# A change to a kernel

A Trainium2 kernel in raw Bass. Each change is traced through the code before it is run; then its result is given, and at the end why.

## The inputs

From the reference program:

~~~python
kernel_name = 'mk_gnn_resnorm_d2_gnn_r32_e8f6f0'
~~~

The reference program's inputs, by name, type and shape:

~~~text
x: float32 [512, 256]
src: int32 [16384]
dst: int32 [16384]
edge_attr_512: float32 [16384, 512]
L0_gnn_m0_w: float32 [512, 256]
L0_gnn_m0_b: float32 [256]
L0_gnn_m1_w: float32 [256, 256]
L0_gnn_m1_b: float32 [256]
L0_gnn_m2_w: float32 [256, 256]
L0_gnn_m2_b: float32 [256]
L0_gnn_d0_w: float32 [256, 1024]
L0_gnn_d0_b: float32 [1024]
L0_gnn_d1_w: float32 [1024, 1024]
L0_gnn_d1_b: float32 [1024]
L0_gnn_d2_w: float32 [1024, 256]
L0_gnn_d2_b: float32 [256]
L0_gnn_ln1_g: float32 [256]
L0_gnn_ln1_b: float32 [256]
L0_gnn_ln2_g: float32 [256]
L0_gnn_ln2_b: float32 [256]
L1_gnn_Wq: float32 [256, 256]
L1_gnn_Wk: float32 [256, 256]
L1_gnn_Wv: float32 [256, 256]
L1_gnn_O_w: float32 [256, 256]
L1_gnn_O_b: float32 [256]
L1_gnn_ln1_w: float32 [256]
L1_gnn_ln1_b: float32 [256]
L1_gnn_f1_w: float32 [256, 512]
L1_gnn_f1_b: float32 [512]
L1_gnn_f2_w: float32 [512, 256]
L1_gnn_f2_b: float32 [256]
L1_gnn_ln2_w: float32 [256]
L1_gnn_ln2_b: float32 [256]
L1_gnn_gru_w_ih: float32 [256, 768]
L1_gnn_gru_w_hh: float32 [256, 768]
L1_gnn_gru_b_ih: float32 [768]
L1_gnn_gru_b_hh: float32 [768]
~~~

## The kernel

This version passes the check below. Parts that the changes do not touch are left out, as marked.

~~~python
from contextlib import ExitStack
import concourse.bass as bass
from concourse import mybir
F32 = mybir.dt.float32
F32R = mybir.dt.float32r
BF16 = mybir.dt.bfloat16
FP16 = mybir.dt.float16
I32 = mybir.dt.int32
ALU = mybir.AluOpType
ACT = mybir.ActivationFunctionType
AX_X = mybir.AxisListType.X
P = 128
N = 512
H = 256
E = 16384
EIN = 512
D = 1024
HEADS = 8
DH = H // HEADS
BLK = 512
TB = BLK // P
NBLK = E // BLK
KE = EIN // P
KH = H // P
KD = D // P
NC = N // P
LN_EPS = 1e-5
PACK_BITS = 12
DIRECT = (NBLK - 2, NBLK - 1)
SORT_BLOCKS = (4,) * 6 + (3,) * 2
SORTS = len(SORT_BLOCKS)
SORT_FIRST = tuple(sum(SORT_BLOCKS[:s]) for s in range(SORTS))
COLS_SORT = max(SORT_BLOCKS) * TB
TILES = COLS_SORT + NC - 1
CHUNK = 5
SORT_TILES = tuple(n * TB + NC - 1 for n in SORT_BLOCKS)
CHUNKS = [(s, c, min(CHUNK, SORT_TILES[s] - c * CHUNK)) for s in range(SORTS) for c in range(-(-SORT_TILES[s] // CHUNK))]
NQ = len(CHUNKS)
COUNT_AFTER = (6, 13, 20, 26)
COUNTS = len(COUNT_AFTER) + 1
ROW = H + 3
RSQRT_SEED = 0x5F3759DF - (1 << 22)
COLS = {}
_at = 0
for _name, _n in (("m0_b", KH), ("m1_b", KH), ("ln1_g", KH), ("ln1_b", KH), ("d0_b", KD), ("d1_b", KD),
                  ("t_ln1_w", KH), ("t_ln1_b", KH), ("f1_b", 4), ("t_ln2_w", KH), ("t_ln2_b", KH)):
    COLS[_name] = (_at, _n)
    _at += _n
NCOLS = _at
ROWS = {}
_at = 0
for _name, _n in (("ln1_g", H), ("ln1_b", H), ("d2_b", H), ("ln2_g", H), ("ln2_b", H), ("O_b", H),
                  ("t_ln1_w", H), ("t_ln1_b", H), ("f2_b", H), ("t_ln2_w", H), ("t_ln2_b", H),
                  ("b_ih", 3 * H), ("b_hh", 3 * H)):
    ROWS[_name] = (_at, _n)
    _at += _n
NROWS = _at
def gnn_kernel(nc, x_rows_d, edges_d, src_d, dst_d, w0_d, w1_d, w2_d, m2b_d, cols_d, rows_d, d0_d, d1_d, d2_d,
               wqk_d, wv_d, wo_d, f1_d, f2_d, wih_d, whh_d, out_d):
    ctx = ExitStack()
    with ctx:
        mem = [ctx]
        def sb(name, shape, dt=F32):
            return mem[0].enter_context(nc.sbuf_tensor(name, shape, dt))
        def sem(name):
            return ctx.enter_context(nc.semaphore(name))
        x_rows = sb("x_rows", [P, NC, H])
        cols = sb("cols", [P, NCOLS])
        d0_w = sb("d0_w", [P, KH, D])
        count = sb("count", [P, NC, N])
        ident = sb("ident", [P, P])
        place_mem = ExitStack()
        mem[0] = place_mem
        iota_i = sb("iota_i", [P, N], I32)
        src_i = sb("src_i", [P, E // P], I32)
        dst_i = sb("dst_i", [P, E // P], I32)
        part_i = sb("part_i", [P, 4, E // P], I32)
        group_hot = sb("group_hot", [P, NC, SORTS, 2 * COLS_SORT - 1], BF16)
        before_me = sb("before_me", [P, P], BF16)
        all_ones = sb("all_ones", [P, P], BF16)
        group_n = sb("group_n", [P, NC, SORTS])
        group_i = sb("group_i", [P, NC, SORTS], I32)
        group_at = sb("group_at", [P, NC, SORTS])
        sort_row = sb("sort_row", [P, SORTS])
# ... lines 85 to 99 left out
        mem[0] = edge_mem
        w_hi_free = sb("w_hi_free", [P, (KE + 2 * KH) * H], I32)
        w_lo = sb("w_lo", [P, (KE + 2 * KH) * H], F32R)
        m2b = sb("m2b", [P, H])
# ... lines 104 to 117 left out
        m2 = sb("m2", [P, 2, TB, ROW])
        sorted_raw = sb("sorted_raw", [P, 2, CHUNK, ROW])
        sorted_hi = sb("sorted_hi", [P, 2, CHUNK, H], F32R)
        sorted_lo = sb("sorted_lo", [P, 2, CHUNK, H], F32R)
        src_hot = sb("src_hot", [P, 2, CHUNK, P], F32R)
        pack_hot = sb("pack_hot", [P, 2, CHUNK, 2 * P], F32R)
        iota = sb("iota", [P, N], FP16)
        no_edge = sb("no_edge", [P, ROW])
        edge_id = sb("edge_id", [P, E // P, ROW - H])
        no_weight = sb("no_weight", [P, P], FP16)
        tile_group = sb("tile_group", [P, SORTS, TB, CHUNK], I32)
        place = sb("place", [P, SORTS * COLS_SORT], I32)
        direct_src = sb("direct_src", [P, len(DIRECT) * TB])
        packed, packed_last = (w_raw[:, at:at + 2 * N].bitcast(I32).rearrange("p (r n) -> p r n", r=2) for at in (0, 2 * N))
        def flat(x, par):
            return x[:, par].rearrange("p k e -> p (k e)")
        HALF_X = KE * BLK // 2
        direct_hot = [flat(x_hi, 0), flat(x_free, 1)]
        direct_pack = [flat(x_lo, 0)[:, i * HALF_X:(i + 1) * HALF_X] for i in range(2)]
        direct_hi = [flat(x_free, 0)[:, 0:HALF_X], flat(x_hi, 1)[:, 0:HALF_X]]
        direct_lo = [flat(x_free, 0)[:, HALF_X:], flat(x_hi, 1)[:, HALF_X:]]
        direct_hot = [x.rearrange("p (t n) -> p t n", t=TB) for x in direct_hot]
        direct_pack, direct_hi, direct_lo = ([x.rearrange("p (t n) -> p t n", t=TB) for x in xs]
                                             for xs in (direct_pack, direct_hi, direct_lo))
        part, part_late = w_raw[:, 2 * N:3 * N].bitcast(I32), w_hi_free[:, 0:N]
        edge_mem.close()
        node_mem = ExitStack()
        mem[0] = node_mem
        rows = sb("rows", [P, NROWS])
        res = sb("res", [P, NC, H])
        hat = sb("hat", [P, NC, H])
        stats = sb("stats", [P, NC, 6])
        mean_var = sb("mean_var", [P, NC, 2])
        half_var = sb("half_var", [P, NC])
        rstd = sb("rstd", [P, NC])
        sq = sb("sq", [P, NC])
        h_rows = sb("h_rows", [P, NC, H])
        skip = sb("skip", [P, NC, H])
        skip2 = sb("skip2", [P, NC, H])
        xp = sb("xp", [P, NC, H])
        act_T = sb("act_T", [P, KH, N])
        bias_sum = sb("bias_sum", [P, 2, H])
        node_mlp_mem = ExitStack()
        mem[0] = node_mlp_mem
        d_T = sb("d_T", [P, 4, N])
        d0_hi = sb("d0_hi", [P, KD, N], F32R)
        d0_lo = sb("d0_lo", [P, KD, N], F32R)
        d1_hi = sb("d1_hi", [P, KD, N], F32R)
        d1_lo = sb("d1_lo", [P, KD, N], F32R)
        d1w_hi = sb("d1w_hi", [P, 2, KD, P], F32R)
        d1w_lo = sb("d1w_lo", [P, 2, KD, P], F32R)
        d2w_hi = sb("d2w_hi", [P, KD, H], F32R)
        d2w_lo = sb("d2w_lo", [P, KD, H], F32R)
        d2_w = d0_w[:].rearrange("p k (j n) -> p (k j) n", n=H)
        node_mlp_mem.close()
        second_mem = ExitStack()
        mem[0] = second_mem
        prod2 = sb("prod2", [P, HEADS * HEADS * DH])
        wqk = sb("wqk", [P, KH, 2 * H])
        wv = sb("wv", [P, KH, H])
        wo = sb("wo", [P, KH, H])
        f1_w = sb("f1_w", [P, KH, 2 * H])
        f2_w = sb("f2_w", [P, 4, H])
        w_ih = sb("w_ih", [P, KH, 3 * H])
        w_hh = sb("w_hh", [P, KH, 3 * H])
        w_rz = sb("w_rz", [P, KH, 2 * H])
        qk_rows = sb("qk_rows", [P, NC, 2 * H])
        v_rows = sb("v_rows", [P, NC, H])
        prod01 = sb("prod01", [P, 2, HEADS * HEADS * DH])
# ... lines 187 to 204 left out
        ps = ctx.enter_context(nc.psum_tensor("ps", [P, 8, 512], F32))
        SUM, CNT = 4, 6
        group_sum = ps[:, SUM:SUM + 2].rearrange("p b (h f) -> p (b h) f", h=2)
        group_cnt = ps[:, CNT:CNT + 2].rearrange("p b (h n) -> p (b h) n", h=2)
        sorted_d = nc.dram_tensor("sorted_rows", (SORTS * TILES * P, ROW), F32, kind="Internal").ap()
        SCORE_BANK, OUT_BANK = (2, 6, 2), (0, 1, 3)
        D0_BANK = (4, 6, 7, 5)
        GRU_BANKS = (0, 4, 6, 0)
        NODE_HALF = (range(0, NC // 2), range(NC // 2, NC))
        NH = N // 2
        HALF = (slice(0, NH), slice(NH, N))
        def col(name, i):
            at, _ = COLS[name]
            return cols[:, at + i:at + i + 1]
        def span(name):
            at, size = ROWS[name]
            return at, at + size
        def row(name, lo=0, n=None):
            at, size = ROWS[name]
            return rows[:, at + lo:at + lo + (n or size)]
        def product_rows(c):
            return ps[:, 4 + c, 0:H]
        def sum_rows(c):
            return group_sum[:, c]
        def turned_bank(half, k):
            return ps[:, 2 + half, k * NH:(k + 1) * NH]
        def row_half(r):
            return r.rearrange("p (a f) -> p a f", a=1).to_broadcast([P, NC // 2, H])
        def bias_row(i):
            return bias_sum[:, i]
        def row_all(name):
            return row(name).rearrange("p (a f) -> p a f", a=1).to_broadcast([P, NC, H])
# ... lines 237 to 243 left out
        ident_zero, ident_ready = sem("ident_zero"), sem("ident_ready")
        w_hi_done, w_split = sem("w_hi_done"), sem("w_split")
        idx_step, group_ready, ranked, placed = sem("idx_step"), sem("group_ready"), sem("ranked"), sem("placed")
        x_hi_done, x_lo_done = sem("x_hi_done"), sem("x_lo_done")
        l0_done, l1_done, l2_done = sem("l0_done"), sem("l1_done"), sem("l2_done")
        gelu0, gelu1, gelu2 = sem("gelu0"), sem("gelu1"), sem("gelu2")
        gelu0_hi, gelu1_hi = sem("gelu0_hi"), sem("gelu1_hi")
        lo0_done, lo1_done = sem("lo0_done"), sem("lo1_done")
        m2_biased, ids_in = sem("m2_biased"), sem("ids_in")
        filled = [sem(f"filled{s}") for s in range(SORTS)]
        scattered = [sem("scattered0"), sem("scattered1")]
        reloaded = [sem("reloaded0"), sem("reloaded1")]
        sorted_hi_done, sorted_ready, sorted_summed = sem("sorted_hi_done"), sem("sorted_ready"), sem("sorted_summed")
        direct_split, direct_hot_done, direct_summed = sem("direct_split"), sem("direct_hot_done"), sem("direct_summed")
        count_out, count_step = sem("count_out"), sem("count_step")
        hat_ready, hat_turned, act_ready = sem("hat_ready"), sem("hat_turned"), sem("act_ready")
        skip_ready = sem("skip_ready")
        d0_done, d1_done, d2_done = sem("d0_done"), sem("d1_done"), sem("d2_done")
        gelu_out, gelu_split = sem("gelu_out"), sem("gelu_split")
        d1w_hi_done, d1w_split = sem("d1w_hi_done"), sem("d1w_split")
        d2w_hi_done, d2w_split = sem("d2w_hi_done"), sem("d2w_split")
        qkv_done, qkv_out = sem("qkv_done"), sem("qkv_out")
        scores_ready, exp_done = sem("scores_ready"), sem("exp_done")
        prod_ready, prod_summed = sem("prod_ready"), sem("prod_summed")
        x1_out, x1_ready, gathered = sem("x1_out"), sem("x1_ready"), sem("gathered")
        rz_weights = sem("rz_weights")
        wqk_ready = sem("wqk_ready")
        bias_sums, b_hi_done, b_split = sem("bias_sums"), sem("b_hi_done"), sem("b_split")
        o_done, f1_done, f1_relu, f2_done = sem("o_done"), sem("f1_done"), sem("f1_relu"), sem("f2_done")
        gru_done, rz_sig = sem("gru_done"), sem("rz_sig")
        cand_ready, cand_tanh = sem("cand_ready"), sem("cand_tanh")
        out_ready, out_stored = sem("out_ready"), sem("out_stored")
        dve_step = sem("dve_step")
        W = [slice(g * KH * H, (g + 1) * KH * H) for g in range(4)]
        K_HALF = (slice(0, KE // 2), slice(KE // 2, KE))
        block = ctx.enter_context(nc.Block())
        def wait(eng, s, value):
            if not isinstance(value, int) or value > 0:
                eng.wait_ge(s, value)
        LAG_PREP, LAG_SUM = 5, 6
        COUNTS_OUT_AT = tuple(q + LAG_SUM + 1 for q in COUNT_AFTER[:-1])
        def bank_x(b):
            return 2 + b % 2
        def bank_y(b):
            return 3 - b % 2
        def last_of_sort(q):
            return q + 1 == NQ or CHUNKS[q + 1][0] != CHUNKS[q][0]
        def place_of(b, t):
            sort = max(s for s in range(SORTS) if SORT_FIRST[s] <= b)
            return sort * COLS_SORT + (b - SORT_FIRST[sort]) * TB + t
        @block.sync
        def _(sp):
            def load_x(b):
                wait(sp, x_lo_done, 2 * (b - 1))
                sp.dma_start(x_raw[:, b % 2].rearrange("p k e -> p (k e)"), edges_d[b]).then_inc(x_loaded[b % 2], 16)
            def fill(s):
                rows_s = sorted_d[s * TILES * P:(s * TILES + SORT_TILES[s]) * P].rearrange("(t p) f -> p t f", p=P)
                all_rows = no_edge[:].rearrange("p (a f) -> p a f", a=1).to_broadcast([P, SORT_TILES[s], ROW])
                sp.dma_start(rows_s, all_rows).then_inc(filled[s], 16)
            def reload(q):
                sort, c, n = CHUNKS[q]
                if c == 0:
                    past = SORT_FIRST[sort] + SORT_BLOCKS[sort]
                    for par in range(2):
                        sp.wait_ge(scattered[par], 64 * ((past + 1 - par) // 2))
                if q >= 2:
                    sp.wait_ge(sorted_ready, q - 1)
                at = (sort * TILES + CHUNK * c) * P
                sp.dma_start(sorted_raw[:, q % 2, 0:n], sorted_d[at:at + n * P].rearrange("(t p) f -> p t f", p=P)
                             ).then_inc(reloaded[q % 2], 16)
            for g, (ws, ks) in enumerate(zip(W[:2], K_HALF)):
                sp.dma_start(w_raw[:, ws], w0_d[:, ws]).then_inc(w_loaded[g], 16)
                sp.dma_start(x_raw[:, 0, ks].rearrange("p k e -> p (k e)"),
                             edges_d[0][:, ks.start * BLK:ks.stop * BLK]).then_inc(x0_loaded[g], 16)
            sp.dma_start(w_raw[:, W[2]], w1_d).then_inc(w_loaded[2], 16)
            sp.dma_start(w_raw[:, W[3]], w2_d).then_inc(w_loaded[3], 16)
            load_x(1)
            load_x(2)
            sp.wait_ge(consts, 1)
            fill(0)
            for b in range(NBLK):
                if b + 3 < NBLK:
                    load_x(b + 3)
                if b % 4 == 1 and b // 4 + 1 < SORTS:
                    fill(b // 4 + 1)
                if b == NBLK - 6:
                    sp.dma_start(x_rows[:].rearrange("p c f -> p (c f)"), x_rows_d).then_inc(early_loaded, 16)
                    sp.dma_start(d0_w[:].rearrange("p a b -> p (a b)"), d0_d).then_inc(early_loaded, 16)
                    sp.wait_ge(placed, 1)
                    sp.dma_start(d1_w[:].rearrange("p a b -> p (a b)"), d1_d).then_inc(early_loaded, 16)
                if b >= LAG_PREP - 1:
                    reload(b - LAG_PREP + 1)
            for q in range(NBLK - LAG_PREP + 1, NQ):
                reload(q)
            sp.wait_ge(direct_summed, len(DIRECT))
            sp.wait_ge(count_step, 1 + 4 * COUNTS)
            sp.dma_start(rows[:], rows_d.to_broadcast([P, NROWS])).then_inc(rows_loaded, 16)
            sp.wait_ge(d0_done, 2 * KD)
            sp.dma_start(d2_w, d2_d.rearrange("p (a b) -> p a b", b=H)).then_inc(d2_loaded, 16)
            sp.wait_ge(d1_done, KD)
            for dst, src in ((wqk, wqk_d), (wv, wv_d), (w_ih, wih_d), (w_hh, whh_d), (wo, wo_d), (f1_w, f1_d), (f2_w, f2_d)):
                sp.dma_start(dst[:].rearrange("p a b -> p (a b)"), src).then_inc(second_loaded, 16)
            for c in range(NC):
                sp.wait_ge(out_ready, c + 1)
                sp.dma_start(out_d[c], hat[:, c]).then_inc(out_stored, 16)
            sp.wait_ge(out_stored, 16 * NC)
        SECOND = 16 * 7
        @block.gpsimd
        def _(pool):
            pool.iota(iota_i[:], [[1, N]], base=0, channel_multiplier=0)
            pool.memset(group_hot[:], 0.0)
            pool.memset(no_edge[:], -1.0).then_inc(consts, 1)
            pool.memset(all_ones[:], 1.0).then_inc(ident_zero, 1)
            pool.memset(no_weight[:], 0.0)
            pool.memset(ident[:], 0.0).then_inc(ident_zero, 1)
            pool.wait_ge(ident_zero, 2)
            pool.affine_select(out=before_me[:], in_=all_ones[:], compare_op=ALU.is_gt, fill=0.0, base=0,
                               pattern=[[1, P]], channel_multiplier=-1)
            pool.affine_select(out=ident[:], in_=ident[:], compare_op=ALU.not_equal, fill=1.0, base=0,
                               pattern=[[-1, P]], channel_multiplier=1).then_inc(ident_ready, 1)
            pool.iota(sort_row[:], [[TILES * P, SORTS]], base=0, channel_multiplier=0,
                      allow_small_or_imprecise_dtypes=True)
            pool.iota(tile_no[:], [[0, SORTS], [CHUNK, TB], [1, CHUNK]], base=0, channel_multiplier=0,
                      allow_small_or_imprecise_dtypes=True).then_inc(consts, 1)
            pool.memset(count[:], 0.0).then_inc(count_step, 1)
            for b in range(DIRECT[0]):
                if b >= 2:
                    pool.wait_ge(scattered[b % 2], 64 * (b // 2))
                if b == 0:
                    pool.wait_ge(placed, 1)
                pool.tensor_copy(m2[:, b % 2, :, H:ROW], edge_id[:, b * TB:(b + 1) * TB]).then_inc(ids_in, 1)
                if b in SORT_FIRST:
                    pool.wait_ge(filled[SORT_FIRST.index(b)], 16)
                pool.wait_ge(ids_in, b + 1)
                for t in range(TB):
                    pool.wait_ge(gelu2, 2 * b + t // 2 + 1)
                    at = place_of(b, t)
                    pool.indirect_dma_start(out=sorted_d, out_offset=bass.IndirectOffsetOnAxis(ap=place[:, at:at + 1], axis=0),
                                            in_=m2[:, b % 2, t], in_offset=None).then_inc(scattered[b % 2], 16)
            pool.wait_ge(rows_loaded, 16)
            for i, (norm_bias, bias) in enumerate((("ln1_b", "d2_b"), ("t_ln1_b", "f2_b"))):
                pool.tensor_tensor(bias_sum[:, i], row(norm_bias), row(bias), ALU.add).then_inc(bias_sums, 2)
            pool.wait_ge(second_loaded, SECOND)
            pool.tensor_tensor(w_rz[:], w_ih[:, :, 0:2 * H], w_hh[:, :, 0:2 * H], ALU.add).then_inc(rz_weights, 1)
            one = slice(0, 1)
            ih, hh = rows[one, slice(*span("b_ih"))], rows[one, slice(*span("b_hh"))]
            pool.tensor_tensor(b_gru[one, 0:2 * H], ih[:, 0:2 * H], hh[:, 0:2 * H], ALU.add).then_inc(bias_sums, 1)
            pool.tensor_copy(b_gru[one, 2 * H:3 * H], ih[:, 2 * H:3 * H]).then_inc(bias_sums, 1)
            pool.tensor_copy(b_gru[one, 3 * H:4 * H], hh[:, 2 * H:3 * H]).then_inc(bias_sums, 1)
        @block.scalar
        def _(act):
            act.dma_start(src_i[:], src_d).then_inc(idx_loaded, 16)
            act.dma_start(dst_i[:], dst_d).then_inc(idx_loaded, 16)
            act.dma_start(cols[:], cols_d).then_inc(cols_loaded, 16)
            act.dma_start(m2b[:], m2b_d[:, 0:H].to_broadcast([P, H])).then_inc(m2b_loaded, 16)
            def round_x(b):
                for h in range(2):
                    if h == 0:
                        act.wait_ge(x_loaded[b % 2], 16 * ((b + 1) // 2))
                        wait(act, l0_done, 2 * (b - 1))
                    nc.scalar.activation(x_hi[:, b % 2, K_HALF[h]], x_raw[:, b % 2, K_HALF[h]],
                                         ACT.Copy).then_inc(x_hi_done, 1)
            def gelu(done, out_hi, bank, bias, rest_done, rests, hi_signal, signal, b, m):
                act.wait_ge(done, 2 * b + m + 1)
                nc.scalar.activation(out_hi[:, m], ps[:, bank], ACT.Gelu, bias=col(bias, m)).then_inc(hi_signal, 1)
                wait(act, rest_done, rests)
                nc.scalar.activation(m_out[:, m], ps[:, bank], ACT.Gelu, bias=col(bias, m)).then_inc(signal, 1)
            def gelu_0(b, m):
                gelu(l0_done, m0_hi, (1, bank_x(b - 1))[m], "m0_b", lo1_done, 2 * (b - 1) + m + 1, gelu0_hi, gelu0, b, m)
            def gelu_1(b, m):
                gelu(l1_done, m1_hi, (0, bank_x(b))[m], "m1_b", lo0_done, 2 * b + m + 1, gelu1_hi, gelu1, b, m)
            def gelu_2(b, h):
                act.wait_ge(m2_biased, 2 * b + h + 1)
                if h == 0:
                    wait(act, scattered[b % 2], 64 * (b // 2))
                two = slice(2 * h, 2 * h + 2)
                rows_in = m2_in[:, h].rearrange("p (t f) -> p t f", t=2)
                last = nc.scalar.activation(m2[:, b % 2, two, 0:H], rows_in, ACT.Gelu)
                if b in DIRECT:
                    i = DIRECT.index(b)
                    act.wait_ge(x_lo_done, 2 * DIRECT[0] + 2)
                    act.wait_ge(l0_done, 2 * b + 2)
                    last = nc.scalar.activation(direct_hi[i][:, two], rows_in, ACT.Gelu)
                last.then_inc(gelu2, 1)
            def round_sorted(q):
                _, _, n = CHUNKS[q]
                act.wait_ge(reloaded[q % 2], 16 * (q // 2 + 1))
                wait(act, sorted_summed, q - 1)
                nc.scalar.activation(sorted_hi[:, q % 2, 0:n], sorted_raw[:, q % 2, 0:n, 0:H],
                                     ACT.Copy).then_inc(sorted_hi_done, 1)
            def counts_out(s):
                if s < COUNTS - 2:
                    act.wait_ge(sorted_summed, COUNT_AFTER[s] + 1)
                else:
                    act.wait_ge(direct_summed, s - COUNTS + 3)
                if s < COUNTS - 1:
                    wait(act, count_step, 1 + 4 * s)
                into = packed if s < COUNTS - 1 else packed_last
                for r in range(2):
                    nc.scalar.activation(into[:, r], ps[:, CNT + r], ACT.Copy).then_inc(count_out, 1)
# ... lines 444 to 478 left out
            def affine(half, scale, bias):
                turned[0] += 1
                act.wait_ge(hat_turned, turned[0])
                for k in range(KH):
                    out, src = act_T[:, k, HALF[half]], turned_bank(half, k)
                    if scale:
                        nc.scalar.activation(out, src, ACT.Identity, bias=col(bias, k),
                                             scale=col(scale, k)).then_inc(act_ready, 1)
                    else:
                        nc.scalar.activation(out, src, ACT.Copy).then_inc(act_ready, 1)
            def round_d1w(m):
                if m >= 2:
                    act.wait_ge(d1_done, m - 1)
                nc.scalar.activation(d1w_hi[:, m % 2], d1_w[:, :, m * P:(m + 1) * P], ACT.Copy).then_inc(d1w_hi_done, 1)
            def gelu_split_out(i, out, bias, hi):
                if i >= 4:
                    act.wait_ge(gelu_split, i - 3)
                nc.scalar.activation(d_T[:, i % 4, 0:hi.shape[-1]], out, ACT.Gelu, bias=bias)
                nc.scalar.activation(hi, out, ACT.Gelu, bias=bias).then_inc(gelu_out, 1)
# ... lines 498 to 507 left out
            for m in range(KD):
# ... lines 509 to 512 left out
                if m in (3, 4):
                    act.wait_ge(d2_loaded, 16)
                    ks = slice((m - 3) * 4, (m - 3) * 4 + 4)
                    nc.scalar.activation(d2w_hi[:, ks], d2_w[:, ks], ACT.Copy).then_inc(d2w_hi_done, 1)
            def qkv(c):
                act.wait_ge(qkv_done, c + 1)
                nc.scalar.activation(qk_rows[:, c], ps[:, c % 2], ACT.Copy).then_inc(qkv_out, 1)
                nc.scalar.activation(v_rows[:, c], ps[:, 4 + c % 2, 0:H], ACT.Copy).then_inc(qkv_out, 1)
# ... lines 521 to 525 left out
            def exponential(c, at):
                act.wait_ge(scores_ready, at)
                nc.scalar.activation(probs[:, c], probs[:, c], ACT.Exp, scale=float(DH) ** -0.5).then_inc(exp_done, 1)
            def sums_out(c, at):
                act.wait_ge(prod_summed, at)
                nc.scalar.activation(x1[:, c], ps[:, OUT_BANK[c], 0:H], ACT.Copy).then_inc(x1_out, 1)
            affine(0, None, None)
            qkv(0)
            qkv(1)
            affine(1, None, None)
            exponential(0, 1)
            exponential(1, 2)
# ... lines 538 to 546 left out
            for half in range(2):
                affine(half, None, None)
            for half in range(2):
                affine(half, "t_ln1_w", "t_ln1_b")
# ... lines 551 to 569 left out
        def _(dve):
            def rest_x(b, h):
                dve.wait_ge(x_hi_done, 2 * b + h + 1)
                ks = K_HALF[h]
                nc.vector.tensor_tensor(x_lo[:, b % 2, ks], x_raw[:, b % 2, ks], x_hi[:, b % 2, ks].bitcast(F32),
                                        ALU.subtract).then_inc(x_lo_done, 1)
            def rest_w(g):
                dve.wait_ge(w_hi_done, g + 1)
                nc.vector.tensor_tensor(w_lo[:, W[g]], w_raw[:, W[g]], w_hi[:, W[g]].bitcast(F32),
                                        ALU.subtract).then_inc(w_split, 1)
            idx_steps = [0]
            def idx(ins):
                idx_steps[0] += 1
                ins.then_inc(idx_step, 1)
            def idx_wait():
                dve.wait_ge(idx_step, idx_steps[0])
            GROUP, LOCAL, FAR, NEAR = range(4)
            def group_edges():
# ... lines 588 to 602 left out
                last.then_inc(group_ready, 1)
                idx(nc.vector.tensor_copy(direct_src[:], src_i[:, DIRECT[0] * TB:]))
                idx(nc.vector.tensor_copy(iota[:], iota_i[:]))
                idx(nc.vector.tensor_copy(edge_id[:, :, 0], part_i[:, LOCAL]))
                idx(nc.vector.tensor_copy(edge_id[:, :, 1], part_i[:, NEAR]))
                idx(nc.vector.tensor_scalar(edge_id[:, :, 2], part_i[:, FAR], float((1 << PACK_BITS) - 1), 1.0, ALU.mult,
                                            ALU.add))
            def place_edges():
# ... lines 611 to 615 left out
                idx_wait()
                idx(nc.vector.tensor_scalar(group_i[:], group_n[:], float(P - 1), None, ALU.add))
                idx_wait()
                idx(nc.vector.tensor_scalar(group_i[:], group_i[:], 7, None, ALU.logical_shift_right))
                idx_wait()
                idx(nc.vector.tensor_scalar(group_at[:, 0], group_i[:, 0], 0.0, None, ALU.mult))
                idx(nc.vector.tensor_copy(group_at[:, 1], group_i[:, 0]))
                idx_wait()
                for g in (2, 3):
                    idx(nc.vector.tensor_tensor(group_at[:, g], group_at[:, g - 1], group_i[:, g - 1], ALU.add))
                    idx_wait()
                one = slice(0, 1)
                for g in (1, 2, 3):
                    at = group_at[one, g].rearrange("p (s a b) -> p s a b", a=1, b=1).to_broadcast([1, SORTS, TB, CHUNK])
                    idx(nc.vector.tensor_tensor(tile_past[one, g - 1], tile_no[one], at, ALU.is_ge))
                row_s = sort_row[:].rearrange("p (a s) -> p a s", a=1).to_broadcast([P, NC, SORTS])
                idx(nc.vector.scalar_tensor_tensor(group_row[:], group_at[:], float(P), row_s, ALU.mult, ALU.add))
                idx_wait()
                idx(nc.vector.tensor_tensor(tile_past[one, 0], tile_past[one, 0], tile_past[one, 1], ALU.add))
                first = group_row[:].rearrange("p g (s a) -> p g s a", a=1).to_broadcast([P, NC, SORTS, COLS_SORT])
                idx(nc.vector.tensor_tensor(rank[:], ranks, first, ALU.add))
                idx_wait()
                idx(nc.vector.tensor_tensor(tile_group[one], tile_past[one, 0], tile_past[one, 2], ALU.add))
                idx(nc.vector.tensor_tensor(rank[:], rank[:], group_hot[:, :, :, COLS_SORT - 1:], ALU.mult))
                idx_wait()
                idx(nc.vector.tensor_reduce(place_f[:], rank[:].rearrange("p g s c -> p (s c) g"), AX_X, ALU.add))
                idx_wait()
                nc.vector.tensor_copy(place[:], place_f[:]).then_inc(placed, 1)
            def rest(hi, lo, signal, done, b, m):
                dve.wait_ge(signal, 2 * b + m + 1)
                nc.vector.tensor_tensor(lo[:, m], m_out[:, m], hi[:, m].bitcast(F32), ALU.subtract).then_inc(done, 1)
            def rest_0(b, m):
                rest(m0_hi, m0_lo, gelu0, lo0_done, b, m)
            def rest_1(b, m):
                rest(m1_hi, m1_lo, gelu1, lo1_done, b, m)
            def biased(b, h):
                dve.wait_ge(l2_done, 2 * b + h + 1)
                wait(dve, gelu2, 2 * b + h - 1)
                two = [P, 2, H]
                nc.vector.tensor_tensor(m2_in[:, h].rearrange("p (t f) -> p t f", t=2),
                                        ps[:, (bank_y(b), 0)[h]].rearrange("p (t f) -> p t f", t=2),
                                        m2b[:].rearrange("p (a f) -> p a f", a=1).to_broadcast(two), ALU.add).then_inc(m2_biased, 1)
            def hot_src(q):
                _, _, n = CHUNKS[q]
                dve.wait_ge(reloaded[q % 2], 16 * (q // 2 + 1))
                wait(dve, sorted_summed, q - 1)
                every = iota[:, 0:P].rearrange("p (a n) -> p a n", a=1).to_broadcast([P, n, P])
                local = sorted_raw[:, q % 2, 0:n, H:H + 1].to_broadcast([P, n, P])
                nc.vector.tensor_tensor(src_hot[:, q % 2, 0:n], every, local, ALU.is_equal)
            def hot_dst(q, t):
                _, _, n = CHUNKS[q]
                if t < n:
                    near, unit = (sorted_raw[:, q % 2, t, H + i:H + i + 1] for i in (1, 2))
                    nc.vector.tensor_scalar(pack_hot[:, q % 2, t], iota[:, 0:2 * P], near, unit, ALU.is_equal, ALU.mult)
            def rest_sorted(q):
                _, _, n = CHUNKS[q]
                dve.wait_ge(sorted_hi_done, q + 1)
                nc.vector.tensor_tensor(sorted_lo[:, q % 2, 0:n], sorted_raw[:, q % 2, 0:n, 0:H],
                                        sorted_hi[:, q % 2, 0:n].bitcast(F32), ALU.subtract).then_inc(sorted_ready, 1)
            def direct_hots(i):
                dve.wait_ge(l0_done, 2 * DIRECT[0] + 2)
                dve.wait_ge(x_lo_done, 2 * NBLK)
                for t in range(TB):
                    at = i * TB + t
                    nc.vector.tensor_scalar(direct_hot[i][:, t], iota[:], direct_src[:, at:at + 1], None, ALU.is_equal)
                    near, unit = (edge_id[:, DIRECT[i] * TB + t, j:j + 1] for j in (1, 2))
                    nc.vector.tensor_scalar(direct_pack[i][:, t], iota[:, 0:2 * P], near, unit, ALU.is_equal,
                                            ALU.mult).then_inc(direct_hot_done, 1)
            def rest_direct(b, h):
                i, two = DIRECT.index(b), slice(2 * h, 2 * h + 2)
                dve.wait_ge(gelu2, 2 * b + h + 1)
                nc.vector.tensor_tensor(direct_lo[i][:, two], m2[:, b % 2, two, 0:H], direct_hi[i][:, two].bitcast(F32),
                                        ALU.subtract).then_inc(direct_split, 1)
            def add_counts(s, r, far):
                dve.wait_ge(count_out, 2 * s + r + 1)
                dve.wait_ge(count_step, 1 + 4 * s + 2 * r + far)
                source = packed if s < COUNTS - 1 else packed_last
                field = part if s < COUNTS - 2 else part_late
                if far:
                    idx(nc.vector.tensor_scalar(field, source[:, r], PACK_BITS, None, ALU.logical_shift_right))
                else:
                    idx(nc.vector.tensor_scalar(field, source[:, r], (1 << PACK_BITS) - 1, None, ALU.bitwise_and))
                idx_wait()
                into = count[:, 2 * r:2 * r + 2, far * H:(far + 1) * H]
                nc.vector.tensor_tensor(into, into, field.rearrange("p (g n) -> p g n", g=2), ALU.add).then_inc(count_step, 1)
# ... lines 701 to 731 left out
                biased(b, 1)
                if q >= 0:
                    for t in range(2, CHUNK):
                        hot_dst(q, t)
                    rest_sorted(q)
                rest_0(b + 1, 1)
            direct_hots(0)
            def prepare(q):
                hot_src(q)
                for t in range(CHUNK):
                    hot_dst(q, t)
                rest_sorted(q)
            prepare(NQ - 4)
            rest_direct(DIRECT[0], 0)
            rest_direct(DIRECT[0], 1)
            rest_1(NBLK - 1, 0)
            rest_1(NBLK - 1, 1)
            prepare(NQ - 3)
            prepare(NQ - 2)
            biased(NBLK - 1, 0)
            biased(NBLK - 1, 1)
            prepare(NQ - 1)
            rest_direct(DIRECT[1], 0)
            rest_direct(DIRECT[1], 1)
            direct_hots(1)
            steps = [0]
            def step(ins):
                steps[0] += 1
                ins.then_inc(dve_step, 1)
                return steps[0]
            def link(ins):
                dve.wait_ge(dve_step, step(ins))
            def moments(chunks):
                cs = slice(chunks[0], chunks[-1] + 1)
                for c in chunks:
                    ins = nc.vector.bn_aggr(mean_var[:, c], stats[:, c])
                link(ins)
                link(nc.vector.tensor_scalar(half_var[:, cs], mean_var[:, cs, 1], LN_EPS, 0.5, ALU.add, ALU.mult))
                link(nc.vector.tensor_scalar(rstd[:, cs].bitcast(I32), half_var[:, cs].bitcast(I32), -0.5,
                                             float(RSQRT_SEED), ALU.mult, ALU.add))
                for _ in range(3):
                    for c in chunks:
                        one = slice(c, c + 1)
                        ins = nc.vector.scalar_tensor_tensor(sq[:, one], rstd[:, one], half_var[:, one], rstd[:, one],
                                                             ALU.mult, ALU.mult)
                    link(ins)
                    link(nc.vector.scalar_tensor_tensor(rstd[:, cs], sq[:, cs], 1.5, rstd[:, cs], ALU.subtract, ALU.mult,
                                                        reverse0=True))
            def normed(src, out, c):
                return nc.vector.tensor_scalar(out[:, c], src[:, c], mean_var[:, c, 0:1], rstd[:, c:c + 1],
                                               ALU.subtract, ALU.mult)
            def sums_and_stats(chunks, done, product, add):
                written = []
                for c in chunks:
                    dve.wait_ge(done, c + 1)
                    written.append(step(nc.vector.tensor_tensor(res[:, c], product(c), add[:, c], ALU.add)))
                for c, at in zip(chunks, written):
                    dve.wait_ge(dve_step, at)
                    ins = nc.vector.bn_stats(stats[:, c], res[:, c])
                link(ins)
            def norm(half, done, product, add):
                sums_and_stats(NODE_HALF[half], done, product, add)
                moments(NODE_HALF[half])
                hats_written(half, lambda c: normed(res, hat, c))
            hats = [0]
            def hats_written(half, one):
                for c in NODE_HALF[half]:
                    one(c).then_inc(hat_ready, 1)
                hats[0] += len(NODE_HALF[half])
            def rows_after(half, weight, bias, add, hat_count):
                dve.wait_ge(hat_ready, hat_count)
                cs = slice(2 * half, 2 * half + 2)
                out = skip if add else h_rows
                link(nc.vector.tensor_tensor(out[:, cs], hat[:, cs], row_half(row(weight)), ALU.mult))
                nc.vector.tensor_tensor(out[:, cs], out[:, cs], row_half(add if add else row(bias)), ALU.add).then_inc(skip_ready, 1)
                skips[0] += 1
            skips = [0]
            def rest_d1w(m):
                dve.wait_ge(d1w_hi_done, m + 1)
                nc.vector.tensor_tensor(d1w_lo[:, m % 2], d1_w[:, :, m * P:(m + 1) * P], d1w_hi[:, m % 2].bitcast(F32),
                                        ALU.subtract).then_inc(d1w_split, 1)
            def rest_gelu(i, n, hi, lo):
                dve.wait_ge(gelu_out, i + 1)
                nc.vector.tensor_tensor(lo, d_T[:, i % 4, 0:n], hi.bitcast(F32), ALU.subtract).then_inc(gelu_split, 1)
            dve.wait_ge(direct_summed, len(DIRECT))
            dve.wait_ge(early_loaded, 48)
            for half in range(2):
                written = [step(nc.vector.scalar_tensor_tensor(res[:, c], sum_rows(c), 1.0 / 30.0, x_rows[:, c], ALU.mult,
                                                               ALU.add)) for c in NODE_HALF[half]]
                for c, at in zip(NODE_HALF[half], written):
                    dve.wait_ge(dve_step, at)
                    last = nc.vector.bn_stats(stats[:, c], res[:, c])
                link(last)
                moments(NODE_HALF[half])
                hats_written(half, lambda c: normed(res, hat, c))
            for i in range(2 * KD):
# ... lines 828 to 834 left out
            for m in range(KD):
# ... lines 836 to 841 left out
                if m == 5:
                    dve.wait_ge(rows_loaded, 16)
                    dve.wait_ge(bias_sums, 4)
                    for half in range(2):
                        rows_after(half, "ln1_g", None, bias_row(0), hats[0])
                    link(nc.vector.tensor_tensor(skip2[:], x_rows[:], row_all("ln2_b"), ALU.add))
                if m in (3, 4):
                    dve.wait_ge(d2w_hi_done, m - 2)
                    ks = slice((m - 3) * 4, (m - 3) * 4 + 4)
                    nc.vector.tensor_tensor(d2w_lo[:, ks], d2_w[:, ks], d2w_hi[:, ks].bitcast(F32),
                                            ALU.subtract).then_inc(d2w_split, 1)
            dve.wait_ge(skip_ready, skips[0])
            def between_norms(chunks):
                marks = [step(nc.vector.scalar_tensor_tensor(res[:, c], res[:, c], mean_var[:, c, 0:1], row("ln2_g"),
                                                             ALU.subtract, ALU.mult)) for c in chunks]
                for i, c in enumerate(chunks):
                    dve.wait_ge(dve_step, marks[i])
                    marks[i] = step(nc.vector.scalar_tensor_tensor(res[:, c], res[:, c], rstd[:, c:c + 1], skip2[:, c],
                                                                   ALU.mult, ALU.add))
                for i, c in enumerate(chunks):
                    dve.wait_ge(dve_step, marks[i])
                    ins = nc.vector.bn_stats(stats[:, c], res[:, c])
                link(ins)
            sums_and_stats(NODE_HALF[0], d2_done, product_rows, skip)
            moments(NODE_HALF[0])
            between_norms(NODE_HALF[0])
            sums_and_stats(NODE_HALF[1], d2_done, product_rows, skip)
            moments(range(NC))
            hats_written(0, lambda c: normed(res, xp, c))
            between_norms(NODE_HALF[1])
            moments(NODE_HALF[1])
            hats_written(1, lambda c: normed(res, xp, c))
            pairs = [P, HEADS, HEADS, DH]
            score_pairs = [P, DH, HEADS, HEADS]
            def score_products(c):
                dve.wait_ge(qkv_out, 2 * c + 2)
                q = qk_rows[:, c, 0:H].rearrange("p (d h a) -> p d h a", h=HEADS, a=1).to_broadcast(score_pairs)
                k = qk_rows[:, c, H:2 * H].rearrange("p (d a g) -> p d a g", a=1, g=HEADS).to_broadcast(score_pairs)
                view = prod[c].rearrange("p (d h g) -> p d h g", h=HEADS, g=HEADS)
                return nc.vector.tensor_tensor(view, q, k, ALU.mult)
            def scores(c, at):
                dve.wait_ge(prod_summed, at)
                part_sums = ps[:, SCORE_BANK[c], 0:H].rearrange("p (d r) -> p r d", d=4)
                link(nc.vector.tensor_reduce(probs[:, c].rearrange("p h g -> p (h g)"), part_sums, AX_X, ALU.add))
            def each_g(t, c):
                return t[:, c * HEADS:(c + 1) * HEADS].rearrange("p (r a) -> p r a", a=1).to_broadcast([P, HEADS, HEADS])
            def less_top(c):
                link(nc.vector.tensor_reduce(top[:, c * HEADS:(c + 1) * HEADS], probs[:, c], AX_X, ALU.max))
                nc.vector.tensor_tensor(probs[:, c], probs[:, c], each_g(top, c), ALU.subtract).then_inc(scores_ready, 1)
            def softmax(c, at):
                dve.wait_ge(exp_done, at)
                one = slice(c * HEADS, (c + 1) * HEADS)
                link(nc.vector.tensor_reduce(total[:, one], probs[:, c], AX_X, ALU.add))
                link(nc.vector.reciprocal(total[:, one], total[:, one]))
                link(nc.vector.tensor_tensor(probs[:, c], probs[:, c], each_g(total, c), ALU.mult))
            def out_products(c):
                sm = probs[:, c].rearrange("p h (g a) -> p g h a", a=1).to_broadcast(pairs)
                v = v_rows[:, c].rearrange("p (g a d) -> p g a d", a=1, g=HEADS).to_broadcast(pairs)
                nc.vector.tensor_tensor(prod[c].rearrange("p (g h d) -> p g h d", h=HEADS, g=HEADS), sm, v,
                                        ALU.mult).then_inc(prod_ready, 1)
            score_products(0).then_inc(prod_ready, 1)
            score_products(1).then_inc(prod_ready, 1)
# ... lines 904 to 911 left out
            out_products(1)
            link(score_products(3))
            link(nc.vector.tensor_reduce(probs[:, 3].rearrange("p h g -> p (h g)"),
                                         prod[3].rearrange("p (d r) -> p r d", d=DH), AX_X, ALU.add))
            less_top(3)
# ... lines 917 to 925 left out
            view = prod[3].rearrange("p (h d g) -> p h d g", h=HEADS, d=DH)
            link(nc.vector.tensor_tensor(view, sm, v, ALU.mult))
            nc.vector.tensor_reduce(x1[:, 3].rearrange("p (h d) -> p h d", h=HEADS), view, AX_X,
                                    ALU.add).then_inc(x1_ready, 1)
            dve.wait_ge(x1_ready, 1)
            dve.wait_ge(x1_out, NC - 1)
            dve.wait_ge(b_hi_done, 1)
            nc.vector.tensor_scalar(ones[0:1], ident[0:1], 0.0, 1.0, ALU.mult, ALU.add)
            nc.vector.tensor_tensor(b_gru_lo[0:1], b_gru[0:1], b_gru_hi[0:1].bitcast(F32), ALU.subtract).then_inc(b_split, 1)
            for half in range(2):
                dve.wait_ge(gathered, half + 1)
                hats_written(half, lambda c: nc.vector.tensor_tensor(hat[:, c], x1[:, c], product_rows(c), ALU.mult))
            for half in range(2):
                norm(half, o_done, product_rows, skip)
                rows_after(half, "t_ln1_w", None, bias_row(1), hats[0])
            for half in range(2):
                dve.wait_ge(skip_ready, skips[0])
# ... lines 943 to 945 left out
            def candidate_in(c):
                dve.wait_ge(rz_sig, c + 1)
                bank = GRU_BANKS[c] + 1
                at = step(nc.vector.tensor_tensor(cand[:, c], ps[:, bank, H:2 * H], rz[:, c, 0:H], ALU.mult))
                kept_at = step(nc.vector.tensor_tensor(kept[:, c], h_rows[:, c], rz[:, c, H:2 * H], ALU.mult))
                dve.wait_ge(dve_step, at)
                nc.vector.tensor_tensor(cand[:, c], cand[:, c], ps[:, bank, 0:H], ALU.add).then_inc(cand_ready, 1)
                dve.wait_ge(dve_step, kept_at)
                link(nc.vector.tensor_tensor(kept[:, c], kept[:, c], xp[:, c], ALU.add))
            def gru_out(c):
                dve.wait_ge(cand_tanh, c + 1)
                link(nc.vector.tensor_tensor(res[:, c], one_less_z[:, c], cand[:, c], ALU.mult))
                link(nc.vector.tensor_tensor(res[:, c], res[:, c], kept[:, c], ALU.add))
                step(nc.vector.bn_stats(stats[:, c], res[:, c]))
            def last_norm(half):
                dve.wait_ge(dve_step, steps[0])
                moments(NODE_HALF[half])
                for c in NODE_HALF[half]:
                    normed(res, hat, c).then_inc(out_ready, 1)
# ... lines 965 to 973 left out
        def _(pe):
            def w(n, k, m, part):
                at = ((0, KE, KE + KH)[n] + k) * H
                return part[:, at + m * P:at + (m + 1) * P]
            def passes(a_hi, a_lo, b_hi, b_lo):
                return (a_hi, b_hi), (a_hi, b_lo), (a_lo, b_hi)
            def layer_0(b, m):
                out = ps[:, (1, bank_x(b - 1))[m]]
                for k in range(KE):
                    if m == 0 and k % 2 == 0:
                        pe.wait_ge(x_lo_done, 2 * b + k // 2 + 1)
                        if b == 0:
                            pe.wait_ge(w_split, k // 2 + 1)
                    ops = passes(w(0, k, m, w_hi), w(0, k, m, w_lo), x_hi[:, b % 2, k], x_lo[:, b % 2, k])
                    for i, (left, right) in enumerate(ops):
                        last = nc.tensor.matmul(out, left, right, start=(k == 0 and i == 0), stop=(k == KE - 1 and i == 2))
                last.then_inc(l0_done, 1)
# ... lines 991 to 1041 left out
            def clear(bank):
                nc.tensor.matmul(ps[:, bank], no_weight[:], iota[:], start=True, stop=True, skip_group_check=True)
# ... lines 1044 to 1067 left out
            def sum_direct(b):
                i = DIRECT.index(b)
                for t in range(TB):
# ... lines 1071 to 1073 left out
                    for g in range(NC):
# ... lines 1075 to 1077 left out
                        last = nc.tensor.matmul(group_cnt[:, g], hot, direct_pack[i][:, t], start=False, stop=True,
                                                skip_group_check=True)
                last.then_inc(direct_summed, 1)
            def keep_warm(products, bank):
                for _ in range(products):
                    nc.tensor.matmul(ps[:, bank, 0:P], ident[:], ident[:], start=True, stop=True)
# ... lines 1084 to 1106 left out
            def turn_rows(src, half):
                for i, c in enumerate(NODE_HALF[half]):
                    hats[0] += 1
                    pe.wait_ge(hat_ready, hats[0])
                    for k in range(KH):
                        last = nc.tensor.transpose(turned_bank(half, k)[:, i * P:(i + 1) * P], src[:, c, k * P:(k + 1) * P],
                                                   ident[:])
                last.then_inc(hat_turned, 1)
                acts[0] += KH
                return acts[0]
            def to_columns(weights, chunks, m, rhs, half, out):
                for k in range(chunks):
                    last = nc.tensor.matmul(out, weights[:, k, m * P:(m + 1) * P], rhs[:, k, HALF[half]], start=(k == 0),
                                            stop=(k == chunks - 1))
                return last
            def to_rows(lhs, chunks, weights, half, done):
                for c in NODE_HALF[half]:
                    for k in range(chunks):
                        last = nc.tensor.matmul(product_rows(c), lhs[:, k, c * P:(c + 1) * P], weights[:, k],
                                                start=(k == 0), stop=(k == chunks - 1))
                    last.then_inc(done, 1)
# ... lines 1128 to 1165 left out
            def qkv(c):
                pe.wait_ge(act_ready, turned[c // 2])
                if c >= 2:
                    pe.wait_ge(qkv_out, 2 * c - 2)
                for bank, weights, width in ((c % 2, wqk_turned, 2 * H), (4 + c % 2, wv, H)):
                    for k in range(KH):
                        last = nc.tensor.matmul(ps[:, bank, 0:width], act_T[:, k, c * P:(c + 1) * P], weights[:, k],
                                                start=(k == 0), stop=(k == KH - 1))
                last.then_inc(qkv_done, 1)
            sums = [0]
            def add_up(c, bank):
                sums[0] += 1
                pe.wait_ge(prod_ready, sums[0])
                for j in range(HEADS):
                    last = nc.tensor.matmul(ps[:, bank, 0:H], ident[:], prod[c][:, j * H:(j + 1) * H],
                                            start=(j == 0), stop=(j == HEADS - 1))
                last.then_inc(prod_summed, 1)
            def gather(s):
                if s < NC - 1:
                    pe.wait_ge(x1_out, s + 1)
                else:
                    pe.wait_ge(x1_ready, 1)
                for c in range(NC):
                    last = nc.tensor.matmul(product_rows(c), count[:, s, c * P:(c + 1) * P], x1[:, s], start=(s == 0),
                                            stop=(s == NC - 1))
                    if s == NC - 1 and c % 2:
                        last.then_inc(gathered, 1)
# ... lines 1193 to 1252 left out
def kernel(**inputs):
# ... lines 1254 to 1257 left out
    def chunked(w):
        return np.ascontiguousarray(w.reshape(-1, P, w.shape[1]).transpose(1, 0, 2).reshape(P, -1))
# ... lines 1260 to 1283 left out
    aps = [nc.dram_tensor(f"in_{n}_dram", v.shape, mybir.dt.from_np(v.dtype), kind="ExternalInput").ap() for n, v in data]
    out = nc.dram_tensor("out_dram", (NC, P, H), F32, kind="ExternalOutput").ap()
# ... lines 1286 to 1289 left out
~~~

## The check

Each version is built for the chip and then run in the instruction-level simulator with its race detector on. The run must end, and the outputs must be finite and agree with the reference within bounds. A version can fail by a data race, a semaphore race, a deadlock, NaN or inf, wrong values, a read of memory that it has not written, or a refusal by the build. The simulator fills memory that was never written with NaN and refuses most reads of bytes that still belong to an earlier tile.

## Change 1, to the kernel above

~~~diff
--- before.py
+++ after.py
@@ -39,7 +39,6 @@
 COUNT_AFTER = (6, 13, 20, 26)
 COUNTS = len(COUNT_AFTER) + 1
 ROW = H + 3
-RSQRT_SEED = 0x5F3759DF - (1 << 22)
 COLS = {}
 _at = 0
 for _name, _n in (("m0_b", KH), ("m1_b", KH), ("ln1_g", KH), ("ln1_b", KH), ("d0_b", KD), ("d1_b", KD),
@@ -148,9 +147,9 @@
         hat = sb("hat", [P, NC, H])
         stats = sb("stats", [P, NC, 6])
         mean_var = sb("mean_var", [P, NC, 2])
-        half_var = sb("half_var", [P, NC])
         rstd = sb("rstd", [P, NC])
-        sq = sb("sq", [P, NC])
+        var_eps = sb("var_eps", [P, NC])
+        minus_half = sb("minus_half", [P, NC])
         h_rows = sb("h_rows", [P, NC, H])
         skip = sb("skip", [P, NC, H])
         skip2 = sb("skip2", [P, NC, H])
@@ -274,6 +273,7 @@
         cand_ready, cand_tanh = sem("cand_ready"), sem("cand_tanh")
         out_ready, out_stored = sem("out_ready"), sem("out_stored")
         dve_step = sem("dve_step")
+        var_ready, rstd_ready, halves = sem("var_ready"), sem("rstd_ready"), sem("halves")
         W = [slice(g * KH * H, (g + 1) * KH * H) for g in range(4)]
         K_HALF = (slice(0, KE // 2), slice(KE // 2, KE))
         block = ctx.enter_context(nc.Block())
@@ -380,9 +380,23 @@
                     at = place_of(b, t)
                     pool.indirect_dma_start(out=sorted_d, out_offset=bass.IndirectOffsetOnAxis(ap=place[:, at:at + 1], axis=0),
                                             in_=m2[:, b % 2, t], in_offset=None).then_inc(scattered[b % 2], 16)
+            norms = [0]
+            def inverse_std(chunks):
+                norms[0] += 1
+                cs = slice(chunks[0], chunks[-1] + 1)
+                pool.wait_ge(var_ready, norms[0])
+                pool.tensor_tensor(rstd[:, cs], var_eps[:, cs], minus_half[:, cs], ALU.pow).then_inc(rstd_ready, 1)
+            pool.wait_ge(direct_summed, len(DIRECT))
+            pool.memset(minus_half[:], -0.5).then_inc(halves, 1)
+            pool.wait_ge(halves, 1)
+            inverse_std(NODE_HALF[0])
+            inverse_std(NODE_HALF[1])
             pool.wait_ge(rows_loaded, 16)
             for i, (norm_bias, bias) in enumerate((("ln1_b", "d2_b"), ("t_ln1_b", "f2_b"))):
                 pool.tensor_tensor(bias_sum[:, i], row(norm_bias), row(bias), ALU.add).then_inc(bias_sums, 2)
+            inverse_std(NODE_HALF[0])
+            inverse_std(range(NC))
+            inverse_std(NODE_HALF[1])
             pool.wait_ge(second_loaded, SECOND)
             pool.tensor_tensor(w_rz[:], w_ih[:, :, 0:2 * H], w_hh[:, :, 0:2 * H], ALU.add).then_inc(rz_weights, 1)
             one = slice(0, 1)
@@ -390,6 +404,9 @@
             pool.tensor_tensor(b_gru[one, 0:2 * H], ih[:, 0:2 * H], hh[:, 0:2 * H], ALU.add).then_inc(bias_sums, 1)
             pool.tensor_copy(b_gru[one, 2 * H:3 * H], ih[:, 2 * H:3 * H]).then_inc(bias_sums, 1)
             pool.tensor_copy(b_gru[one, 3 * H:4 * H], hh[:, 2 * H:3 * H]).then_inc(bias_sums, 1)
+            for _ in ("o", "f2", "out"):
+                for half in range(2):
+                    inverse_std(NODE_HALF[half])
         @block.scalar
         def _(act):
             act.dma_start(src_i[:], src_d).then_inc(idx_loaded, 16)
@@ -766,17 +783,10 @@
                 for c in chunks:
                     ins = nc.vector.bn_aggr(mean_var[:, c], stats[:, c])
                 link(ins)
-                link(nc.vector.tensor_scalar(half_var[:, cs], mean_var[:, cs, 1], LN_EPS, 0.5, ALU.add, ALU.mult))
-                link(nc.vector.tensor_scalar(rstd[:, cs].bitcast(I32), half_var[:, cs].bitcast(I32), -0.5,
-                                             float(RSQRT_SEED), ALU.mult, ALU.add))
-                for _ in range(3):
-                    for c in chunks:
-                        one = slice(c, c + 1)
-                        ins = nc.vector.scalar_tensor_tensor(sq[:, one], rstd[:, one], half_var[:, one], rstd[:, one],
-                                                             ALU.mult, ALU.mult)
-                    link(ins)
-                    link(nc.vector.scalar_tensor_tensor(rstd[:, cs], sq[:, cs], 1.5, rstd[:, cs], ALU.subtract, ALU.mult,
-                                                        reverse0=True))
+                nc.vector.tensor_scalar(var_eps[:, cs], mean_var[:, cs, 1], LN_EPS, None, ALU.add).then_inc(var_ready, 1)
+                norms[0] += 1
+                dve.wait_ge(rstd_ready, norms[0])
+            norms = [0]
             def normed(src, out, c):
                 return nc.vector.tensor_scalar(out[:, c], src[:, c], mean_var[:, c, 0:1], rstd[:, c:c + 1],
                                                ALU.subtract, ALU.mult)
~~~

### Trace

1. Hunks, in order.
- `RSQRT_SEED` is removed.
- `half_var` and `sq` are removed. `var_eps` and `minus_half` are added, each [P, NC], 16 bytes per partition. The node_mem order becomes mean_var, rstd, var_eps, minus_half.
- Semaphores `var_ready`, `rstd_ready` and `halves` are added.
- GpSimd gets `inverse_std`, a wait on `direct_summed`, a memset of `minus_half`, and calls placed before and after the bias sums and after the b_gru copies.
- VectorE `moments` loses the integer seed and three Newton rounds. It writes `var_eps`, increments `var_ready` and waits for `rstd_ready`.

2. Layout. Three [P, 4] buffers stood after mean_var and three stand there now. From node_mem's start: rows 4352 x 4 = 17408, res 4096, hat 4096, stats 96, mean_var 32, so the triple starts at 25728. Before: half_var 25728, rstd 25760, sq 25792. Now: rstd 25728, var_eps 25760, minus_half 25792. The total is unchanged and h_rows and later buffers keep their addresses.

3. Do two engines count the same calls? VectorE calls `moments` for half 0 and half 1 in the first loop (1, 2). Then come `moments(NODE_HALF[0])`, `moments(range(NC))` and `moments(NODE_HALF[1])` (3, 4, 5). The loop `norm(half, o_done, ...)` gives 6 and 7. GpSimd calls half 0, half 1; then half 0, range(NC), half 1; then three pairs. The first seven agree in order and in slice. The remaining four are for the f2 norm and the output norm. `last_norm` shows one `moments(NODE_HALF[half])`, but its calls and the f2 norm's call are in omitted lines. The text tuple `("o", "f2", "out")` agrees with the weights t_ln1, t_ln2 and the output norm; nothing printed contradicts four.

4. Values on the semaphores. Trip 1: VectorE increments `var_ready` to 1, GpSimd waits 1, writes `rstd[:, 0:2]`, and increments `rstd_ready` to 1, for which VectorE waits. Trip 4: both at 4, slice 0:4. Trip 11: both at 11. Each semaphore has one incrementing engine, and VectorE cannot make increment n+1 before GpSimd has finished n. No wait can be met by another increment. `halves` goes 0 to 1 once.

5. Could the new GpSimd order form a cycle? Before trips 1 and 2 GpSimd needs `direct_summed` 2, which VectorE also needs at that place. Its scatters are all issued before it, and they are needed for the sorted sums; they are not moved. After trip 2 GpSimd waits `rows_loaded`, which sync issues after `count_step` reaches 1 + 4*5 = 21. Those counts are not held behind any later GpSimd work: trips 1 and 2 are already done. VectorE's `dve.wait_ge(bias_sums, 4)` at m == 5 comes between trips 2 and 3, and GpSimd makes both bias sums there, 2 + 2 = 4. This closes.

6. Trips 3 to 5 now stand before `pool.wait_ge(second_loaded, SECOND)`. Does VectorE need w_rz or b_gru before trip 5? The path from trip 3 to trip 5 prints waits on `d2_done`, on dve_step and, inside `moments`, on `rstd_ready` only. `d2_done` comes from the node MLP, with no GRU weights. `dve.wait_ge(b_hi_done, 1)` comes later, after attention, and before trip 6. GpSimd makes b_gru after trip 5 and before trip 6. So the order is trip 5, b_gru, b_hi_done, trip 6 on both sides. No cycle there. The added delay of w_rz and b_gru only makes their writes later; their readers wait on `rz_weights` and `bias_sums`, signalled by the same instructions as before.

7. Reuse of rstd across engines. Previously VectorE wrote rstd; now GpSimd does, so the order of its writes after older readers has to be traced again. Trip 2 writes columns 2:4, while the normalised half 0 reads columns 0:2. Trip 3 writes 0:2 again; the first normed half 0 signalled `hat_ready`, and `rows_after` at m == 5 waits `hat_ready` at the full count. Trip 4 writes 0:4: `between_norms(NODE_HALF[0])` read rstd 0:2 in instructions whose marks it waits for before bn_stats. Columns 2:4 were last read by the first normed, also covered. Trip 5 writes 2:4, read by `between_norms(NODE_HALF[1])`, with marks waited.

8. Trip 6 writes 0:2, last read by `normed(res, xp, c)`. Those signal `hat_ready`, PE's `turn_rows` waits for it, and the chain through act_T, qkv and the products returns to VectorE before `o_done`. Trip 8 follows `rows_after`, which waits `hat_ready`. For trip 10 the f2 hats must be consumed before the GRU; the exact lines are partly omitted, but `candidate_in` waits on `rz_sig`.

9. Reuse of var_eps. VectorE rewrites it only after `dve.wait_ge(rstd_ready, norms[0])`, so GpSimd's read is complete. The first write follows `link(ins)` on bn_aggr, so mean_var is visible; this matters because the Trainium skill says DRAIN does not make a same-engine read-after-write safe. After the wait, `normed` reads mean_var and rstd, both finished. `between_norms` does likewise.

10. minus_half lies over the edge phase's memory, and GpSimd now writes it under only `pool.wait_ge(direct_summed, len(DIRECT))`. Are earlier owners finished? The edge buffers feed the matmuls that end in `direct_summed` = 2: the hi gelu outputs, hots, rests and splits are consumed by PE, whose matmuls the Trainium skill states complete in program order. Scatters from m2 are waited for by `reload` before the sorted sums. The exact place of the last sorted sum is in omitted lines.

11. The late users are `packed`, `packed_last` and `part_late`, which run on after `direct_summed`. part_late is the first 2048 bytes of w_hi_free. The addresses of w_hi_free and w_raw are omitted. However, bytes 25792 to 25808 were sq, written by the passing code in the first `moments`. The final count copies by ScalarE wait only on `direct_summed` 2, so an overlap would have had nothing ordering it there either. No overlap follows from the printed lines.

12. GpSimd neighbours: the memset of minus_half is followed by `pool.wait_ge(halves, 1)`, which settles write before read. `pool.tensor_tensor(..., ALU.pow)` takes three fp32 SBUF operands of equal shape, [128, 2] or [128, 4], no PSUM. Is pow a legal GpSimd tensor_tensor operation? The Trainium skill does not say; the shapes and memory are legal, and this remains a residual risk.

13. Values. Variance + 1e-5 is positive, and (var + eps)^-0.5 is the wanted reciprocal deviation, which the Newton code approximated. The 0.5 factor disappears with half_var consistently. No printed line outside `moments` uses half_var, sq or RSQRT_SEED.

14. Weighing. No certain fault was found. The riskiest new access is GpSimd's rewrite of `rstd[:, cs]`, closed by `pool.wait_ge(var_ready, norms[0])` behind VectorE's waits on marks and `hat_ready`. Remaining doubt is pow's acceptance on GpSimd and the omitted calls of the last four norms. The forecast is a pass.

Verdict before the run: it passes the check (chance of passing: 79 in 100).

### Result

The version passed the check.

## Why change 1 passed

A near version produced NaN or inf:

~~~text
NonfiniteError: rstd has 128 nonfinite elements, 100%
~~~

From that version to this one:

~~~diff
--- before.py
+++ after.py
@@ -149,4 +149,6 @@
         mean_var = sb("mean_var", [P, NC, 2])
         rstd = sb("rstd", [P, NC])
+        var_eps = sb("var_eps", [P, NC])
+        minus_half = sb("minus_half", [P, NC])
         h_rows = sb("h_rows", [P, NC, H])
         skip = sb("skip", [P, NC, H])
@@ -272,5 +274,5 @@
         out_ready, out_stored = sem("out_ready"), sem("out_stored")
         dve_step = sem("dve_step")
-        var_ready, rstd_ready = sem("var_ready"), sem("rstd_ready")
+        var_ready, rstd_ready, halves = sem("var_ready"), sem("rstd_ready"), sem("halves")
         W = [slice(g * KH * H, (g + 1) * KH * H) for g in range(4)]
         K_HALF = (slice(0, KE // 2), slice(KE // 2, KE))
@@ -384,5 +386,8 @@
                 cs = slice(chunks[0], chunks[-1] + 1)
                 pool.wait_ge(var_ready, norms[0])
-                pool.tensor_tensor(rstd[:, cs], mean_var[:, cs, 1], mean_var[:, cs, 0], ALU.pow).then_inc(rstd_ready, 1)
+                pool.tensor_tensor(rstd[:, cs], var_eps[:, cs], minus_half[:, cs], ALU.pow).then_inc(rstd_ready, 1)
+            pool.wait_ge(direct_summed, len(DIRECT))
+            pool.memset(minus_half[:], -0.5).then_inc(halves, 1)
+            pool.wait_ge(halves, 1)
             inverse_std(NODE_HALF[0])
             inverse_std(NODE_HALF[1])
@@ -775,7 +780,9 @@
                 dve.wait_ge(dve_step, step(ins))
             def moments(chunks):
+                cs = slice(chunks[0], chunks[-1] + 1)
                 for c in chunks:
                     ins = nc.vector.bn_aggr(mean_var[:, c], stats[:, c])
-                ins.then_inc(var_ready, 1)
+                link(ins)
+                nc.vector.tensor_scalar(var_eps[:, cs], mean_var[:, cs, 1], LN_EPS, None, ALU.add).then_inc(var_ready, 1)
                 norms[0] += 1
                 dve.wait_ge(rstd_ready, norms[0])
~~~

GpSimd now computes `rstd`, so the base and the exponent of `ALU.pow` must both be right. VectorE writes the base: after `link(ins)` on `bn_aggr`, a `tensor_scalar` puts variance plus `LN_EPS` into `var_eps` and then increments `var_ready`. GpSimd writes the exponent itself: `pool.memset(minus_half[:], -0.5).then_inc(halves, 1)`, held by `pool.wait_ge(halves, 1)`. The result is (variance + eps)^-0.5, and VectorE reads it only after `dve.wait_ge(rstd_ready, norms[0])`.

The near version used `mean_var[:, cs, 1]` as base and `mean_var[:, cs, 0]` as exponent: variance without eps, raised to the mean. That is not a reciprocal deviation, and nothing bounds it. Its message, `rstd has 128 nonfinite elements, 100%`, fits one column of `rstd`: 128 partitions by one, as `normed` and `between_norms` read it, whereas each pow writes at least two columns. The reader is only likely, since no instruction is named. Which call gave the first nonfinite value, and whether by a zero base or by overflow, is not shown.

The deciding rule, base variance plus eps and exponent -0.5, comes from the code. The message shows that the other operands fail.

The trace in hindsight. The forecast was right. Steps 9, 12 and 13 decided it: `var_eps` is complete before `var_ready`, `minus_half` is settled by `halves`, and the formula is the wanted one. The layout sum recounts to 25728, and the count of calls and the values of `var_ready` agree with the printed lines.

The result settles, for the simulator, the doubt of step 12 over pow on GpSimd, the four calls that step 3 left to the text tuple, and the overlap questions of steps 10 and 11. Steps 3, 8, 10 and 11 rested partly on left-out lines. Running pow on GpSimd on a chip was not run.

To carry over. When a power operation on another engine replaces an iterative reciprocal square root, check that the base is variance plus eps and the exponent a written -0.5, that a semaphore carries the base to the engine that reads it, and that a wait or an explicit drain stands between the exponent's write and its read on one engine.
